# A change to a kernel

A Trainium2 kernel in raw Bass. Each change is traced through the code before it is run; then its result is given, and at the end why.

## The inputs

From the reference program:

~~~python
kernel_name = 'mk_vit_tower_cls_d4_tok_img768_r4_af86bf'
~~~

The reference program's inputs, by name, type and shape:

~~~text
x: float32 [64, 64, 64, 3]
cls_tok: float32 [1, 1, 192]
L0_tok_W: float32 [768, 192]
L0_tok_b: float32 [192]
L0_tok_pos_emb: float32 [16, 192]
L0_attn_qkv_w: float32 [576, 192]
L0_attn_qkv_b: float32 [576]
L0_attn_proj_w: float32 [192, 192]
L0_attn_proj_b: float32 [192]
L0_attn_q_norm_w: float32 [16]
L0_attn_k_norm_w: float32 [16]
L0_ffn_norm1_w: float32 [192]
L0_ffn_w_qkv: float32 [192, 1152]
L0_ffn_w_out: float32 [768, 192]
L0_ffn_norm2_w: float32 [192]
L0_ffn_w_router: float32 [192, 16]
L0_ffn_w_gate_up: float32 [16, 192, 768]
L0_ffn_w_down: float32 [16, 384, 192]
L1_attn_A_real: float32 [192, 64]
L1_attn_A_imag: float32 [192, 64]
L1_attn_B_mat: float32 [192, 64]
L1_attn_C_mat: float32 [192, 64]
L1_attn_log_delta: float32 [192]
L1_ffn_w1: float32 [768, 192]
L1_ffn_b1: float32 [768]
L1_ffn_alpha_w1: float32 [768]
L1_ffn_alpha_a1: float32 [192]
L1_ffn_w2: float32 [192, 768]
L1_ffn_b2: float32 [192]
L1_ffn_alpha_w2: float32 [192]
L1_ffn_alpha_a2: float32 [768]
L2_attn_qkv_w: float32 [576, 192]
L2_attn_qkv_b: float32 [576]
L2_attn_qkv_B: float32 [576, 192]
L2_attn_proj_w: float32 [192, 192]
L2_attn_proj_b: float32 [192]
L2_attn_proj_B: float32 [192, 192]
L2_ffn_moe0_W1: float32 [192, 768]
L2_ffn_moe0_b1: float32 [768]
L2_ffn_moe0_W2: float32 [768, 192]
L2_ffn_moe0_b2: float32 [192]
L2_ffn_A1_W: float32 [5, 192, 768]
L2_ffn_A1_b: float32 [5, 768]
L2_ffn_A2_W: float32 [5, 768, 192]
L2_ffn_A2_b: float32 [5, 192]
L2_ffn_G_W: float32 [6, 192, 2]
L2_ffn_mids: int32 [64]
L3_attn_sp_w: float32 [16, 192]
L3_attn_sp_b: float32 [16]
L3_attn_in_w: float32 [576, 192]
L3_attn_in_b: float32 [576]
L3_attn_out_w: float32 [192, 192]
L3_attn_out_b: float32 [192]
L3_attn_qw: float32 []
L3_ffn_Wg: float32 [192, 4]
L3_ffn_bg: float32 [4]
L3_ffn_W1: float32 [4, 192, 768]
L3_ffn_b1: float32 [4, 768]
L3_ffn_W2: float32 [4, 768, 192]
L3_ffn_b2: float32 [4, 192]
~~~

## The kernel

This version passes the check below. Parts that the changes do not touch are left out, as marked.

~~~python
from contextlib import ExitStack
import numpy as np
import concourse.bass as bass
from concourse import mybir
from concourse.alu_op_type import AluOpType as ALU
F32 = mybir.dt.float32
BF16 = mybir.dt.bfloat16
I32 = mybir.dt.int32
U32 = mybir.dt.uint32
ACT = mybir.ActivationFunctionType
AX_X = mybir.AxisListType.X
B = 64
NP = 16
N = NP + 1
T = B * N
D = 192
# ... lines 17 to 34 left out
KVH = 3
WD = 64
# ... lines 37 to 39 left out
NE = 16
EF = 384
NX = 4
MOE_TILES = (2 * T + NE * 127) // 128
TOP1_TILES = (T + NX * 127) // 128
MASKED = -1e30
class Env:
    def __init__(self, nc, ctx):
        self.nc, self.ctx, self.of_stage = nc, ctx, []
    def sb(self, name, shape, dt=F32):
        return self.ctx.enter_context(self.nc.sbuf_tensor(name, shape, dt))
    def keep_sem(self, name):
        return self.ctx.enter_context(self.nc.semaphore(name))
    def sem(self, name):
        self.of_stage.append(self.nc.alloc_semaphore(name))
        return self.of_stage[-1]
    def idle_products(self, n, bank):
        for _ in range(n):
# ... lines 58 to 68 left out
    def __init__(self, env, name, x, done, counts, var_banks=(1,) * NC):
        self.env, self.x, self.done, self.counts, self.var_banks = env, x, done, counts, var_banks
# ... lines 71 to 85 left out
        nc, env = self.env.nc, self.env
# ... lines 87 to 90 left out
        nc, env = self.env.nc, self.env
# ... lines 92 to 95 left out
        nc, env = self.env.nc, self.env
# ... lines 97 to 101 left out
        nc, env = self.env.nc, self.env
# ... lines 103 to 109 left out
        nc, env = self.env.nc, self.env
# ... lines 111 to 117 left out
        nc, env = self.env.nc, self.env
# ... lines 119 to 121 left out
    def overlapped(self, first, second, engine, start, stop=NC, begun=False):
# ... lines 123 to 128 left out
class Weights:
    def __init__(self, env, region, name, dram):
        self.env, self.region, self.name, self.dram = env, region, name, dram
        self.allocate()
    def sb(self, n, shape, dt=F32):
        return self.region.enter_context(self.env.nc.sbuf_tensor(f"{self.name}_{n}", shape, dt))
    def sem(self, n):
        return self.env.keep_sem(f"{self.name}_{n}")
class NarrowWeights(Weights):
    def allocate(self):
        self.wqkv, self.wo = self.sb("wqkv", [HD, 2, 3 * D]), self.sb("wo", [HD, 2, D])
        self.w_in, self.wo_in = self.sem("w_in"), self.sem("wo_in")
# ... lines 141 to 144 left out
    def load(self, sp):
        sp.dma_start(self.wqkv[:], self.dram["wqkv"]).then_inc(self.w_in, 16)
        sp.dma_start(self.wo[:], self.dram["wo"]).then_inc(self.wo_in, 16)
        if "wsp" in self.dram:
            sp.dma_start(self.wsp[:], self.dram["wsp"]).then_inc(self.wo_in, 16)
            sp.dma_start(self.gate[:, 0:1], self.dram["qw"].broadcast_to([128, 1])).then_inc(self.gate_in, 16)
class WideWeights(Weights):
    def allocate(self):
        self.wq, self.wk = self.sb("wq", [HD, 2, QH * WD]), self.sb("wk", [HD, 2, KVH * 2 * WD])
        self.wv, self.wo = self.sb("wv", [HD, 2, KVH * WD]), self.sb("wo", [128, QH // 2, D])
        self.w_in = self.sem("w_in")
    def load(self, sp):
        for n, w in (("wq", self.wq), ("wk", self.wk), ("wv", self.wv), ("wo", self.wo)):
            sp.dma_start(w[:], self.dram[n]).then_inc(self.w_in, 16)
class QuantisedWeights(Weights):
    def allocate(self):
        NF = FF // 128
        self.w1, self.w2 = self.sb("w1", [HD, 2, FF]), self.sb("w2", [128, NF, D])
        self.rows = self.sb("rows", [(FF + D) // HD, HD])
# ... lines 164 to 168 left out
        self.w_in, self.rows_in, self.m_in, self.inverse_in = (self.sem(n) for n in ("w_in", "rows_in", "m_in", "inverse_in"))
        self.inverse_dram = self.env.nc.dram_tensor(self.name + "_inverse", (FF + D,), F32).ap()
    def load(self, sp):
        d = self.dram
        sp.dma_start(self.rows[0:FF // HD], d["aw1"].rearrange("o (p f) -> (o p) f", f=HD)).then_inc(self.rows_in, 16)
        sp.dma_start(self.rows[FF // HD:], d["aw2"].rearrange("o (p f) -> (o p) f", f=HD)).then_inc(self.rows_in, 16)
        sp.dma_start(self.w1[:], d["w1"]).then_inc(self.w_in, 16)
        sp.dma_start(self.w2[:], d["w2"]).then_inc(self.w_in, 16)
        sp.dma_start(self.m1r[:], d["aa1"].broadcast_to([128, D])).then_inc(self.m_in, 16)
        sp.dma_start(self.m2r[:], d["aa2"].broadcast_to([128, FF])).then_inc(self.m_in, 16)
class ClassWeights(Weights):
    def allocate(self):
        self.w1, self.w2 = self.sb("w1", [HD, 6, 2, FF]), self.sb("w2", [128, 6, FF // 128, D])
        self.gw = self.sb("gw", [HD, 2, NCLS, 2])
        self.gw_in, self.w_in = self.sem("gw_in"), [self.sem(f"w{i}_in") for i in range(6)]
    def load(self, sp):
        sp.dma_start(self.gw[:], self.dram["gw"]).then_inc(self.gw_in, 16)
        for i in range(6):
            w1d = self.dram["p1"] if i == 0 else self.dram["e1"][i - 1]
            w2d = self.dram["p2"] if i == 0 else self.dram["e2"][i - 1]
            sp.dma_start(self.w1[:, i], w1d.rearrange("(a p) f -> p a f", p=HD)).then_inc(self.w_in[i], 16)
            sp.dma_start(self.w2[:, i], w2d.rearrange("(j p) f -> p j f", p=128)).then_inc(self.w_in[i], 16)
class RouterWeights(Weights):
    def allocate(self):
        E = self.dram["wr"].shape[2]
        self.wr, self.small_in = self.sb("wr", [HD, 2, E]), self.sem("small_in")
        if "bg" in self.dram:
            self.bg, self.b2 = self.sb("bg", [128, E]), self.sb("b2", [128, E, D])
    def load(self, sp):
        sp.dma_start(self.wr[:], self.dram["wr"]).then_inc(self.small_in, 16)
        if "bg" in self.dram:
            sp.dma_start(self.bg[:], self.dram["bg"].broadcast_to(self.bg.shape)).then_inc(self.small_in, 16)
            sp.dma_start(self.b2[:], self.dram["b2"].broadcast_to(self.b2.shape)).then_inc(self.small_in, 16)
class ExpertWeights(Weights):
    def allocate(self):
        up, down = self.dram["up"], self.dram["down"]
        self.E, rows = up.shape[0], up.shape[1]
# ... lines 206 to 213 stand in the diff
    link(V.tensor_tensor(out_re, a_re, b_re, ALU.mult))
    link(V.tensor_tensor(tmp, a_im, b_im, ALU.mult))
    link(V.tensor_tensor(out_re, out_re, tmp, ALU.subtract))
# ... lines 217 to 219 left out
class Response:
    def __init__(self, env, region, dram):
        nc = env.nc
        def sb(n, shape):
            return region.enter_context(nc.sbuf_tensor("response_" + n, shape, F32))
        self.env, self.prm_dram = env, dram["prm"]
# ... lines 226 to 245 left out
        V = nc.vector
# ... lines 247 to 249 left out
        def link(ins):
            steps[0] += 1
            ins.then_inc(self.dve_step, 1)
            dve.wait_ge(self.dve_step, steps[0])
# ... lines 254 to 283 left out
    def on_pool(self, pool, part):
        V, t, y, z, tw, sq, prm = self.env.nc.gpsimd, self.t, self.y, self.z, self.tw, self.sq, self.prm
        def link(ins):
            self.steps += 1
            ins.then_inc(self.pool_step, 1)
            pool.wait_ge(self.pool_step, self.steps)
# ... lines 290 to 316 left out
        for i, at, n in ((), ((0, 2, 1), (0, 3, 1), (1, 4, 2), (1, 6, 2), (2, 8, 4), (2, 12, 4), (3, 16, 1)))[part]:
# ... lines 318 to 322 left out
        if part == 1:
            pool.sem_inc(self.ready, 1)
    def sum_up(self, dve):
        dve.wait_ge(self.ready, 1)
        self.env.nc.vector.reduce_sum(self.env.taps[:], self.y[:], AX_X)
def stage_tokens(env, patches, w, pos, response, ahead=()):
    nc = env.nc
    with ExitStack() as ctx:
# ... lines 331 to 337 stand in the diff
        eps_ready = env.sem("eps_ready")
        ln = Norm(env, "tok_ln", env.x, placed, [2 * (c + 1) for c in range(NC)])
        block = ctx.enter_context(nc.Block())
        @block.sync
        def _(sp):
            sp.dma_start(ws[:], w).then_inc(w_in, 16)
# ... lines 344 to 354 stand in the diff
            act.dma_start(env.vec[:], env.vec_dram).then_inc(env.vec_in, 16)
            act.dma_start(posb[:], pos).then_inc(pos_in, 16)
            act.dma_start(response.prm[:], response.prm_dram).then_inc(response.prm_in, 16)
            act.dma_start(env.con[:], env.con_dram).then_inc(env.con_in, 16)
            act.wait_ge(env.vec_in, 16)
            c3 = cols(env, "cls")[0:HD, :]
            nc.scalar.activation(env.h4[:, :, :, 0], c3[:, :, None].broadcast_to([HD, 2, B]), ACT.Copy).then_inc(cls_in, 1)
            response.on_scalar(act)
            act.preload_act_table_set("natural_log_exp_and_others")
            act.wait_ge(eps_ready, 1)
            ln.overlapped(ln.square, ln.rstd, act, 0)
        @block.gpsimd
        def _(pool):
            pool.memset(zero[:], 0.0).then_inc(zero_ready, 1)
            pool.memset(env.ln_eps[:], LN_EPS)
            pool.memset(env.rms_eps[:], RMS_EPS).then_inc(eps_ready, 1)
            response.on_pool(pool, 0)
        @block.tensor
        def _(pe):
            pe.wait_ge(w_in, 16)
# ... lines 375 to 414 left out
def stage_narrow_attention(env, name, weights, rms=False, quantum=False, response=None, ahead=()):
    nc = env.nc
    x, ps = env.x, env.ps
    HP = HN + 1 if quantum else HN
    keys_on_vector = rms or quantum
    with ExitStack() as ctx:
        def sb(n, shape, dt=F32):
            return ctx.enter_context(nc.sbuf_tensor(name + "_" + n, shape, dt))
        def sem(n):
            return env.sem(name + "_" + n)
        wqkv, wo, w_in, wo_in = weights.wqkv, weights.wo, weights.w_in, weights.wo_in
# ... lines 426 to 463 left out
        maxed, shifted, expd, summed, inverted = (sem(n) for n in ("maxed", "shifted", "expd", "summed", "inverted"))
# ... lines 465 to 984 left out
    def __init__(self, env, name, src, dst, w, bank, ready_src=None, per_chunk=1):
        self.bank = env.ps[bank]
        self.env, self.src, self.dst, self.w, self.ready_src, self.per_chunk = env, src, dst, w, ready_src, per_chunk
# ... lines 988 to 993 left out
        nc, env = self.env.nc, self.env
# ... lines 995 to 1000 left out
        nc, env = self.env.nc, self.env
# ... lines 1002 to 1008 left out
        nc, env = self.env.nc, self.env
# ... lines 1010 to 1021 left out
def stage_wide_attention(env, name, weights, ahead=()):
    nc = env.nc
    x, x2, ps = env.x, env.x2, env.ps
    JQ = QH // 2
    R = JQ * N
    KC = KVH * N
    KS = KVH * SLOT
    TQK = JQ + KVH
    NT = TQK + 2
    RB = 4
    with ExitStack() as ctx:
        def sb(n, shape, dt=F32):
            return ctx.enter_context(nc.sbuf_tensor(name + "_" + n, shape, dt))
        def sem(n):
            return env.sem(name + "_" + n)
        wq, wk, wv, wo, w_in = weights.wq, weights.wk, weights.wv, weights.wo, weights.w_in
# ... lines 1038 to 1056 left out
        scored, masked, maxed, shifted, expd, summed, inverted, normed = (
# ... lines 1058 to 1070 left out
        def _(pe):
            def project(c, t):
# ... lines 1073 to 1082 left out
                if t < TQK:
                    w, at, rows = (wq, 128 * t, 128) if t < JQ else (wk, 128 * (t - JQ), 128)
                else:
                    w, at, rows = (wv, 0, 2 * WD) if t == TQK else (wv, 2 * WD, WD)
# ... lines 1087 to 1274 left out
        def _(dve):
            def swap(c, t):
# ... lines 1277 to 1279 left out
                if c == 0:
                    dve.wait_ge(swapped, r + 1)
                    nc.vector.tensor_tensor(raw[:, r % RB].rearrange("p (i n) -> p i n", n=N),
                                            ps[2 + t % 2][:, 0:CW].rearrange("p (i n) -> p i n", n=N),
                                            env.cos[:, None, :].broadcast_to([128, IC, N]), ALU.mult).then_inc(cos_done, 1)
# ... lines 1285 to 1295 left out
            def shift(g):
# ... lines 1297 to 1300 left out
                nc.vector.tensor_tensor(s[:], sc, env.causal[:, None, None, :].broadcast_to([R, 2, GI, KC]), ALU.add).then_inc(masked, 1)
                dve.wait_ge(masked, g + 1)
                nc.vector.reduce_max(mx[:], s[:], AX_X).then_inc(maxed, 1)
                dve.wait_ge(maxed, g + 1)
                nc.vector.tensor_tensor(s[:], s[:], mx[:, :, :, None].broadcast_to([R, 2, GI, KC]), ALU.subtract).then_inc(shifted, 1)
            def normalise(g):
                dve.wait_ge(expd, g + 1)
                nc.vector.reduce_sum(sm[:], s[:], AX_X).then_inc(summed, 1)
                dve.wait_ge(summed, g + 1)
                nc.vector.reciprocal(sm[:], sm[:]).then_inc(inverted, 1)
# ... lines 1311 to 1355 left out
def stage_routed_ffn(env, name, router, experts, src, E, K, TL, norm_out, load_experts=False):
    nc = env.nc
    ps = env.ps
    top2 = K == 2
    RT = 128
    NR = -(-T // RT)
    LAST = T - (NR - 1) * RT
# ... lines 1363 to 1366 left out
    KU = [HD if top2 else HD + 1, HD]
    assert TL * RT >= T * K + E * (RT - 1) - RT + 1 and TL % 2 == 0
    with ExitStack() as ctx:
        def sb(n, shape, dt=F32):
            return ctx.enter_context(nc.sbuf_tensor(name + "_" + n, shape, dt))
        def sem(n):
# ... lines 1373 to 1398 stand in the diff
            sem(n) for n in ("zeroed", "prefix_ready", "rank_ready", "slots_ready", "tiles_ready"))
        xt_ready, xt_moved, scattered = sem("xt_ready"), sem("xt_moved"), sem("scattered")
        w_ready = sem("w_ready")
# ... lines 1402 to 1408 stand in the diff
        norm_at = {}
        for c in range(NC if norm_out else 0):
# ... lines 1411 to 1413 left out
        block = ctx.enter_context(nc.Block())
        def rows(t):
            return LAST if t == NR - 1 else RT
        def wait(eng, s, value):
            if not isinstance(value, int) or value > 0:
                eng.wait_ge(s, value)
        def tiles_loop(eng, body):
            for i in range(2):
                body(i, i, 2)
            with eng.Fori(1, TL // 2 - 2) as it:
                for u in range(2):
                    body(it * 2 + u, u, 2)
            for i in range(TL - 4, TL):
                body(i, i % 2, min(2, TL - 1 - i))
        def i_half(i, p):
# ... lines 1429 to 1439 stand in the diff
            for t in range(NR):
                for a in range(2):
                    last = nc.tensor.matmul(ps[7][0:rows(t), t * E:(t + 1) * E], src[:, a, t * RT:t * RT + rows(t)], wr[:, a], start=a == 0, stop=a == 1)
# ... lines 1443 to 1452 left out
            nc.tensor.matmul(ps[6][:, NR * E:(NR + 1) * E], env.ones, before[:, NR], start=True, stop=True).then_inc(rank_ready, 1)
            def turn_x(i, p):
                pe.wait_ge(x_in[p], i_half(i, p) * 16 + 16)
                wait(pe, x_moved, i)
# ... lines 1457 to 1461 left out
            def up(i, p):
                e = expert(i)
                pe.wait_ge(w_ready, e + 1)
                pe.wait_ge(x_moved, i + 1)
                for u in range(2):
                    if top2:
                        wait(pe, hid_ready if u else acted, i - 1)
                    else:
                        wait(pe, acted, i * 2 + (u - 3))
# ... lines 1471 to 1475 left out
            def turn_hidden(i, p):
                for f in range(HF):
# ... lines 1478 to 1482 left out
                    wait(pe, h_moved, n - 1)
# ... lines 1484 to 1487 left out
            def down(i, p):
                e = expert(i)
                pe.wait_ge(h_moved, i * HF + HF)
                wait(pe, y_moved, i)
                for j in range(NH):
                    last = nc.tensor.matmul(ps[7][:, 0:D], hidt[:, p, j], wd[:, bass.ds(e, 1), j, :].rearrange("p e f -> p (e f)"),
                                            start=j == 0, stop=j == NH - 1)
                last.then_inc(down_ready, 1)
            def norm_steps(t):
# ... lines 1497 to 1503 stand in the diff
            turn_x(0, 0)
            turn_x(1, 1)
            up(0, 0)
            def body(i, p, ahead):
                if ahead >= 1:
                    up(i + 1, 1 - p)
                turn_hidden(i, p)
                if ahead >= 2:
                    turn_x(i + 2, p)
                if not isinstance(i, int) or i >= 1:
                    down(i - 1, 1 - p)
            tiles_loop(pe, body)
            down(TL - 1, 1)
            for t in range(NR):
# ... lines 1518 to 1524 stand in the diff
                    last = nc.tensor.transpose(ps[2 + t % 4][0:HD, a * RT:a * RT + rows(t)], yb[0][0:rows(t), t, a * HD:(a + 1) * HD],
                                               env.ident[0:rows(t), 0:rows(t)])
# ... lines 1527 to 1531 left out
        def _(act):
            for b in range(-(-NR // 2)):
# ... lines 1534 to 1544 stand in the diff
                wait(act, up_ready, i * 2 - 2)
                nc.scalar.activation(xf[0:HD, p].rearrange("p a r -> p (a r)"), ps[0][0:HD, 0:2 * RT], ACT.Copy).then_inc(x_moved, 1)
                if more:
                    load_x(i + 2, p)
            def nonlinear(i, p):
                for u in range(1 if top2 else 2):
                    act.wait_ge(up_ready, i * 2 + (u + 1))
                    if top2:
                        wait(act, hid_ready, i - 1)
                        nc.scalar.activation(gs[:, p], ps[2 + 2 * p][:, 0:BW], ACT.Silu).then_inc(acted, 1)
                    else:
                        wait(act, h_turned, i * HF - HF)
                        nc.scalar.activation(hid[:, p, u * BW:(u + 1) * BW], ps[2 + 2 * p + u][:, 0:BW], ACT.Gelu).then_inc(acted, 1)
            def move_hidden(i, p):
                for f in range(HF):
                    act.wait_ge(h_turned, i * HF + (f + 1))
                    wait(act, down_ready, i - 1)
                    nc.scalar.activation(hidt[:, p, 3 * f:3 * f + 3].rearrange("p j r -> p (j r)"),
                                         ps[(1, 6)[(p * HF + f) % 2]][:, 0:BW], ACT.Copy).then_inc(h_moved, 1)
            act.wait_ge(scattered, 16 * K * NR)
# ... lines 1565 to 1569 left out
            def body(i, p, ahead):
                if ahead >= 1:
                    nonlinear(i + 1, 1 - p)
                move_hidden(i, p)
                if ahead >= 2:
                    move_x(i + 2, p, not isinstance(i, int) or i + 4 < TL)
# ... lines 1576 to 1580 left out
        def _(pool):
            pool.memset(lg[:], 0.0).then_inc(zeroed, 1)
            if not top2:
                pool.wait_ge(zeroed, 1)
# ... lines 1585 to 1607 stand in the diff
            steps = [0]
            def link(ins):
                steps[0] += 1
                ins.then_inc(chain, 1)
# ... lines 1612 to 1626 stand in the diff
                logits = ps[7][0:n, lo * E:hi * E].rearrange("p (t e) -> p t e", e=E)
                if top2:
                    last = V.tensor_copy(lg[0:n, lo:hi], logits)
                else:
                    last = V.tensor_tensor(lg[0:n, lo:hi], logits, bg[0:n, None, :].broadcast_to([n, hi - lo, E]), ALU.add)
            link(last)
            link(V.reduce_max(r0[:], lg[:], AX_X))
            valid = env.valid[:, :, None].broadcast_to([RT, NR, E])
            if top2:
                V.tensor_tensor(pr[:], lg[:], over(r0), ALU.subtract).then_inc(exp_in, 1)
                dve.wait_ge(exp_out, 1)
                link(V.reduce_sum(r0[:], pr[:], AX_X))
                link(V.reciprocal(r0[:], r0[:]))
                link(V.tensor_tensor(pr[:], pr[:], over(r0), ALU.mult))
# ... lines 1641 to 1701 stand in the diff
                wait(dve, h_turned, i - 1)
                V.tensor_tensor(hid[:, p], ps[3 + 2 * p][:, 0:BW], gs[:, p], ALU.mult).then_inc(hid_ready, 1)
            def move_y(i, p):
                dve.wait_ge(down_ready, i + 1)
                wait(dve, y_out[p], i_half(i, p) * 16)
                if top2:
                    V.tensor_copy(ys[:, p], ps[7][:, 0:D]).then_inc(y_moved, 1)
# ... lines 1709 to 1714 stand in the diff
                if top2 and ahead >= 1:
# ... lines 1716 to 1721 stand in the diff
                dve.wait_ge(out_turned, t + 1)
                hc = env.h[:, :, t * RT:t * RT + rows(t)]
                V.tensor_tensor(hc, hc, ps[2 + t % 4][0:HD, 0:2 * RT].rearrange("p (a r) -> p a r", a=2)[:, :, 0:rows(t)], ALU.add)\
                    .then_inc(added, 1)
            def norm_steps(t):
                for part, c in sorted(norm_at.get(t, [])):
                    (ln.centre, ln.scale)[part](dve, c)
# ... lines 1729 to 1737 stand in the diff
                norm_steps(t - 1)
            add(NR - 1)
            norm_steps(NR - 1)
# ... lines 1741 to 1743 left out
def stage_convolution(env, name, quant, ahead=()):
    nc = env.nc
    x, ps = env.x, env.ps
# ... lines 1747 to 1750 left out
    with ExitStack() as ctx:
        def sb(n, shape, dt=F32):
            return ctx.enter_context(nc.sbuf_tensor(name + "_" + n, shape, dt))
        def sem(n):
            return env.sem(name + "_" + n)
# ... lines 1756 to 1765 left out
        def _(sp):
            quant.load(sp)
            sp.wait_ge(inverted, 1)
            sp.dma_start(quant.inverse_dram.rearrange("(p f) -> p f", f=HD), quant.rows[:]).then_inc(inverse_out, 16)
# ... lines 1770 to 1792 left out
        def _(act):
            for n, (a, j) in enumerate(work):
                nc.scalar.activation(diag[:, n], env.ident[0:HD, 0:HD], ACT.Copy, scale=env.taps[:, a, j:j + 1]).then_inc(diag_ready, 1)
            ln.overlapped(ln.square, ln.rstd, act, 0)
        @block.gpsimd
        def _(pool):
            pool.wait_ge(quant.w_in, 32)
# ... lines 1800 to 1804 left out
        def _(dve):
            V = nc.vector
            dve.wait_ge(quant.rows_in, 32)
            V.reciprocal(quant.rows[:], quant.rows[:]).then_inc(inverted, 1)
# ... lines 1809 to 1827 left out
            def link(ins):
                steps[0] += 1
                ins.then_inc(mean_step, 1)
                dve.wait_ge(mean_step, steps[0])
# ... lines 1832 to 1853 left out
def stage_quantised_ffn(env, name, weights):
    nc = env.nc
    x, ps = env.x, env.ps
    NF = FF // 128
    with ExitStack() as ctx:
        def sb(n, shape, dt=F32):
            return ctx.enter_context(nc.sbuf_tensor(name + "_" + n, shape, dt))
        def sem(n):
            return env.sem(name + "_" + n)
# ... lines 1863 to 1971 left out
def stage_class_ffn(env, name, weights, ahead=()):
    nc = env.nc
    x, ps = env.x, env.ps
# ... lines 1975 to 1981 left out
    with ExitStack() as ctx:
        def sb(n, shape, dt=F32):
            return ctx.enter_context(nc.sbuf_tensor(name + "_" + n, shape, dt))
        def sem(n):
            return env.sem(name + "_" + n)
        w1, w2, gw, gw_in, w_in = weights.w1, weights.w2, weights.gw, weights.gw_in, weights.w_in
# ... lines 1988 to 2062 left out
        def _(act):
            act.wait_ge(gw_in, 16)
            nc.scalar.activation(gwx[:].rearrange("p a n g d -> p (a n g) d"),
                                 gw[:].rearrange("p a n g -> p (a n g)")[:, :, None].broadcast_to([HD, 4 * NCLS, HD]), ACT.Copy).then_inc(gw_spread, 1)
# ... lines 2067 to 2071 left out
            nc.scalar.activation(z1[:].rearrange("p n b -> p (n b)"), ps[1][0:HD, 0:XW], ACT.Copy).then_inc(z1_moved, 1)
# ... lines 2073 to 2087 left out
        def _(dve):
            V = nc.vector
            for s in range(NPS):
# ... lines 2091 to 2095 left out
                if s == 0:
                    dve.wait_ge(z1_moved, 1)
                    z0 = ps[0][0:HD, 0:XW].rearrange("p (n b) -> p n b", b=B)
                    V.tensor_tensor(gate[:, 0], z0, z1[:], ALU.is_gt).then_inc(gates_ready, 1)
# ... lines 2100 to 2125 left out
def tiles(v):
    return np.ascontiguousarray(np.asarray(v).reshape(-1, 128).T)
COLS = {}
def slots(v):
# ... lines 2130 to 2132 left out
def pack_columns(parts):
    out, at = [], 0
# ... lines 2135 to 2143 left out
def constants():
# ... lines 2145 to 2155 left out
    cos = np.tile(np.cos(angle), (2, 1)).astype(np.float32)
    sin = np.tile(np.sin(angle) * np.where(d % 2, 1, -1)[:, None], (2, 1)).astype(np.float32)
    causal = np.full((128, KVH * N), MASKED, np.float32)
    r = np.arange(QH // 2 * N)
    kc = np.arange(KVH * N)
    seen = ((r[:, None] // N) // (QH // KVH // 2) == kc[None] // N) & (kc[None] % N <= r[:, None] % N)
    causal[:len(r)][seen] = 0.0
    ones = np.ones((128, 128), np.float32)
    earlier = np.triu(np.ones((128, 128), np.float32), 1)
# ... lines 2165 to 2174 stand in the diff
    with ctx:
        env = Env(nc, ctx)
        env.h = env.sb("h", [HD, 2, T])
        env.h4 = env.h[:, :, :].rearrange("p a (b n) -> p a b n", n=N)
        env.x = env.sb("x", [HD, 2, T])
        env.x2 = env.sb("x2", [HD, 2, T])
        env.taps = env.sb("taps", [HD, 2, N])
        env.sq = env.sb("ln_sq", [HD, 2, 2, CW])
        env.rs = env.sb("ln_rs", [HD, 2, CW])
        env.ln_eps = env.sb("ln_eps", [128, 1])
        env.rms_eps = env.sb("rms_eps", [128, 1])
        env.vec = env.sb("vec", [128, d["vec"].shape[1]])
        env.vec_dram = d["vec"]
        env.vec_in = env.keep_sem("vec_in")
        env.con = env.sb("con", [128, con_n])
        env.con_dram = d["con"]
        env.con_in = env.keep_sem("con_in")
        def con(name, rows):
            a, n = con_at[name]
            return env.con[0:rows, a:a + n]
        env.mean_w, env.head_mask, env.head_mean, env.ident = con("mean_w", HD), con("head_mask", HD), con("head_mean", HD), con("ident", 128)
# ... lines 2196 to 2203 stand in the diff
        env.ps = [env.psall[:, i, :] for i in range(8)]
        def of(name):
            return {n[len(name) + 1:]: ap for n, ap in d.items() if n.startswith(name + "_")}
        moe_router = RouterWeights(env, ctx, "moe_router", of("moe"))
# ... lines 2208 to 2216 left out
        with ExitStack() as region:
            experts = ExpertWeights(env, region, "moe", of("moe"))
            stage_routed_ffn(env, "moe", moe_router, experts, env.x2, NE, 2, MOE_TILES, norm_out=True, load_experts=True)
            env.end_stage()
        with ExitStack() as region:
# ... lines 2222 to 2234 left out
            with ExitStack() as inner:
                f3_router = RouterWeights(env, inner, "f3_router", of("f3"))
                f3 = ExpertWeights(env, inner, "f3", of("f3"))
# ... lines 2238 to 2247 left out
def prepare(inp):
# ... lines 2249 to 2298 left out
    at, con_at = 0, {}
# ... lines 2300 to 2316 left out
~~~

## The check

Each version is built for the chip and then run in the instruction-level simulator with its race detector on. The run must end, and the outputs must be finite and agree with the reference within bounds. A version can fail by a data race, a semaphore race, a deadlock, NaN or inf, wrong values, a read of memory that it has not written, or a refusal by the build. The simulator fills memory that was never written with NaN and refuses most reads of bytes that still belong to an earlier tile. The race detector takes semaphore waits and drains, with what follows from them, as order. Queue order serves between TensorE's matmuls and transposes, except in the row-tile case below; on another engine it does not order a compute instruction's write after an earlier compute instruction's read, whatever the distance. It also counts as data races, when nothing orders them, two engines on one PSUM bank and 32-partition quadrant, reads included; two matmuls from different row tiles of one tiling mode into one bank and quadrant; and two Pool instructions in which different Q7 cores both read or both write the same 16 partitions, the cores being counted from each operand's start partition. A wait on an engine's compute instruction covers its earlier compute instructions. Most reads of SBUF or PSUM bytes last written under another tensor's name are refused, padding included.

## Change 1, to the kernel above

~~~diff
--- before.py
+++ after.py
@@ -206,8 +206,8 @@
         self.wu = self.sb("wu", [rows, self.E, 2, up.shape[3]])
         self.wd = self.sb("wd", [128, self.E, down.shape[1] // 128, D])
         self.w_in = [self.sem(f"w{e}_in") for e in range(self.E)]
-    def load(self, sp):
-        for e in range(self.E):
+    def load(self, sp, some=None):
+        for e in some or range(self.E):
             sp.dma_start(self.wu[:, e], self.dram["up"][e]).then_inc(self.w_in[e], 16)
             sp.dma_start(self.wd[:, e], self.dram["down"][e].rearrange("(j p) f -> p j f", p=128)).then_inc(self.w_in[e], 16)
 def complex_product(link, V, out_re, out_im, a_re, a_im, b_re, b_im, tmp):
@@ -331,7 +331,7 @@
         px = ctx.enter_context(nc.sbuf_tensor("patch_px", [128, NC, KP, IC * NP], F32))
         ws = ctx.enter_context(nc.sbuf_tensor("patch_w", [128, KP, D], F32))
         posb = ctx.enter_context(nc.sbuf_tensor("patch_pos", [HD, 2, NP], F32))
-        zero = ctx.enter_context(nc.sbuf_tensor("slots_zeros", [128, D], F32))
+        zero = ctx.enter_context(nc.sbuf_tensor("slots_zeros", [128, D + 1], F32))
         w_in, pos_in, zero_ready = env.sem("tok_w_in"), env.sem("tok_pos_in"), env.sem("zero_ready")
         px_in = [env.sem(f"tok_px{c}_in") for c in range(NC)]
         posb_ready, embedded, cls_in, placed = (env.sem("tok_" + n) for n in ("posb_ready", "embedded", "cls_placed", "placed"))
@@ -344,11 +344,12 @@
             for c in range(NC):
                 sp.dma_start(px[:, c], patches[c]).then_inc(px_in[c], 16)
             sp.wait_ge(zero_ready, 1)
-            sp.dma_start(env.x_slots.rearrange("(t p) f -> p t f", p=128), zero[:, None, :].broadcast_to([128, MOE_TILES, D]))\
-                .then_inc(env.slots_zero, 16)
+            for slots, tiles in ((env.x_slots["moe"], MOE_TILES), (env.x_slots["f3"], TOP1_TILES)):
+                sp.dma_start(slots.rearrange("(t p) f -> p t f", p=128), zero[:, None, :].broadcast_to([128, tiles, D + 1]))\
+                    .then_inc(env.slots_zero, 16)
             for weights in ahead:
                 weights.load(sp)
-            sp.wait_ge(env.slots_zero, 16)
+            sp.wait_ge(env.slots_zero, 32)
         @block.scalar
         def _(act):
             act.preload_act_table_set("natural_log_exp_and_others")
@@ -1373,26 +1374,28 @@
             return env.sem(name + "_" + n)
         wr, wu, wd = router.wr, experts.wu, experts.wd
         chosen = sb("chosen", [RT, NR, E])
-        lg, pr, t0, t1, t2, t3 = (sb(n, [RT, NR, E]) for n in ("lg", "pr", "t0", "t1", "t2", "t3"))
+        lg, pr, t1, t2 = (sb(n, [RT, NR, E]) for n in ("lg", "pr", "t1", "t2"))
+        picked, place = sb("picked", [RT, K, NR, E]), sb("place", [RT, K, NR, E])
         before = sb("before", [RT, NR + 1, E])
-        r0, r1 = sb("r0", [RT, NR]), sb("r1", [RT, NR])
+        r0, r2 = sb("r0", [RT, NR]), sb("r2", [RT, K, NR])
         cnt = sb("cnt", [RT, 4, E])
         tile_cmp, tile_sum, tile_expert = sb("tile_cmp", [1, TL, E]), sb("tile_sum", [1, TL]), sb("tile_expert", [1, TL], I32)
         slot = sb("slot", [RT, K, NR], U32)
-        share = sb("share", [RT, 2, NR])
-        xtok = sb("xtok", [RT, NR, D])
-        xs = sb("xs", [RT, 2, D])
+        xtok = sb("xtok", [RT, K, NR, D + 1])
+        xs = sb("xs", [RT, 2, D + 1])
+        back = sb("back", [RT, TL], U32)
         xf = sb("xf", [KU[0], 2, 2, RT])
         hid = sb("hid", [RT, 2, FN])
         hidt = sb("hidt", [128, 2, NH, RT])
         ys = sb("ys", [RT, 2, D])
-        yb = [xtok] + [sb("yb", [RT, NR, D]) for _ in range(K - 1)]
+        yb = [xtok[:, k, :, 0:D] for k in range(K)]
         if top2:
-            top8 = sb("top8", [RT, NR, 8])
+            share = sb("share", [RT, 2, NR])
+            top8, at8, at = sb("top8", [RT, NR, 8]), sb("at8", [RT, NR, 8], U32), sb("at", [RT, K, NR])
             gs = sb("gs", [RT, 2, BW])
         else:
             bg, b2 = router.bg, router.b2
-        x_slots, y_slots = env.x_slots, env.y_slots
+        x_slots, y_rows, AT = env.x_slots[name], env.y_rows, MOE_TILES * 128
         small_in, w_in = router.small_in, experts.w_in
         routed, exp_in, exp_out, chain = (sem(n) for n in ("routed", "logits_shifted", "logits_exp", "router_steps"))
         zeroed, prefix_ready, rank_ready, slots_ready, tiles_ready = (
@@ -1402,7 +1405,8 @@
         x_in, y_out = [sem("x0_in"), sem("x1_in")], [sem("y0_out"), sem("y1_out")]
         x_turned, x_moved, up_ready, acted, hid_ready, h_turned, h_moved, down_ready, y_moved = (
             sem(n) for n in ("x_turned", "x_moved", "up_ready", "acted", "hid_ready", "hid_turned", "hid_moved", "down_ready", "y_moved"))
-        y_back = [sem(f"y{t}_back") for t in range(NR)]
+        y_back = [sem(f"y{b}_back") for b in range(-(-NR // 2))]
+        numbered, row_taken = sem("numbered"), sem("row_taken")
         summed, weighed, out_turned, added = sem("share_summed"), sem("weighed"), sem("out_turned"), sem("added")
         ones_ready = sem("ones_ready")
         ln = Norm(env, name + "_ln", env.x, added, [-(-(c + 1) * CW // RT) for c in range(NC)])
@@ -1429,11 +1433,29 @@
             return i // 2 if isinstance(i, int) else (i - p) // 2
         @block.sync
         def _(sp):
+            FIRST = 8
             if load_experts:
-                experts.load(sp)
-            for e in range(E):
+                experts.load(sp, range(FIRST))
+            for e in range(min(E, FIRST)):
                 sp.wait_ge(w_in[e], 32)
                 sp.sem_inc(w_ready, 1)
+            if load_experts:
+                for p in range(2):
+                    sp.wait_ge(x_in[p], 16)
+                experts.load(sp, range(FIRST, E))
+            for e in range(FIRST, E):
+                sp.wait_ge(w_in[e], 32)
+                sp.sem_inc(w_ready, 1)
+            for p in range(2):
+                sp.wait_ge(y_out[p], 16 * (TL // 2))
+            for b in range(-(-NR // 2)):
+                for k in range(K):
+                    t, n = 2 * b, min(2, NR - 2 * b)
+                    if rows(t) == RT:
+                        sp.dma_start(yb[k][:, t:t + n], y_rows[AT + k * T + t * RT:AT + k * T + (t + n) * RT, :].rearrange("(t p) d -> p t d", p=RT))\
+                            .then_inc(y_back[b], 16)
+                    else:
+                        sp.dma_start(yb[k][0:LAST, t], y_rows[AT + k * T + t * RT:AT + k * T + T, :]).then_inc(y_back[b], 16)
         @block.tensor
         def _(pe):
             pe.wait_ge(small_in, 16 if top2 else 48)
@@ -1497,7 +1519,7 @@
                 for part, c in sorted(norm_at.get(t, [])):
                     (ln.mean, ln.var)[part](pe, c)
             pe.wait_ge(tiles_ready, 1)
-            pe.wait_ge(xt_moved, -(-NR // 2))
+            pe.wait_ge(xt_moved, K * -(-NR // 2))
             pe.wait_ge(slots_ready, 1)
             if not top2:
                 pe.wait_ge(ones_ready, 1)
@@ -1518,7 +1540,7 @@
                 if top2:
                     pe.wait_ge(weighed, t + 1)
                 else:
-                    pe.wait_ge(y_back[t], 16)
+                    pe.wait_ge(y_back[t // 2], 16)
                 if t >= 4:
                     pe.wait_ge(added, t - 3)
                 for a in range(2):
@@ -1534,11 +1556,14 @@
                 act.wait_ge(xt_ready, b + 1)
                 n = rows(2 * b)
                 w = min(2, NR - 2 * b)
-                nc.scalar.activation(xtok[0:n, 2 * b:2 * b + w].rearrange("p t d -> p (t d)"), ps[1 + b][0:n, 0:w * D], ACT.Copy).then_inc(xt_moved, 1)
+                for k in range(K):
+                    nc.scalar.activation(xtok[0:n, k, 2 * b:2 * b + w, 0:D], ps[1 + b][0:n, 0:w * D].rearrange("p (t d) -> p t d", d=D), ACT.Copy)\
+                        .then_inc(xt_moved, 1)
             if top2:
                 act.wait_ge(exp_in, 1)
                 nc.scalar.activation(pr[:], pr[:], ACT.Exp).then_inc(exp_out, 1)
             def load_x(i, p):
+                wait(act, row_taken, i - 1)
                 act.dma_start(xs[:, p], x_slots[bass.ds(i * RT, RT), :]).then_inc(x_in[p], 16)
             def move_x(i, p, more):
                 act.wait_ge(x_turned, i + 1)
@@ -1585,23 +1610,20 @@
                 pool.memset(xf[HD:HD + 1], 1.0).then_inc(ones_ready, 1)
                 pool.wait_ge(ones_ready, 1)
             pool.memset(before[:, 0], 0.0).then_inc(zeroed, 1)
-            pool.wait_ge(env.slots_zero, 16)
+            pool.tensor_copy(xtok[:, :, :, D], env.row_no[:, 0:K * NR].rearrange("p (k t) -> p k t", k=K)).then_inc(numbered, 1)
+            pool.wait_ge(env.slots_zero, 32)
             pool.wait_ge(slots_ready, 1)
-            pool.wait_ge(xt_moved, -(-NR // 2))
+            pool.wait_ge(xt_moved, K * -(-NR // 2))
+            pool.wait_ge(numbered, 1)
             for t in range(NR):
                 for k in range(K):
                     nc.gpsimd.indirect_dma_start(x_slots, bass.IndirectOffsetOnAxis(ap=slot[0:rows(t), k, t:t + 1], axis=0),
-                                                 xtok[0:rows(t), t], None).then_inc(scattered, 16)
-            def body(i, p, ahead):
+                                                 xtok[0:rows(t), k, t], None).then_inc(scattered, 16)
+            for i in range(TL):
+                pool.wait_ge(row_taken, i + 1)
                 pool.wait_ge(y_moved, i + 1)
-                pool.dma_start(y_slots[bass.ds(i * RT, RT), :], ys[:, p]).then_inc(y_out[p], 16)
-            tiles_loop(pool, body)
-            for p in range(2):
-                pool.wait_ge(y_out[p], 16 * (TL // 2))
-            for t in range(NR):
-                for k in range(K):
-                    nc.gpsimd.indirect_dma_start(yb[k][0:rows(t), t], None, y_slots,
-                                                 bass.IndirectOffsetOnAxis(ap=slot[0:rows(t), k, t:t + 1], axis=0)).then_inc(y_back[t], 16)
+                nc.gpsimd.indirect_dma_start(y_rows, bass.IndirectOffsetOnAxis(ap=back[:, i:i + 1], axis=0), ys[:, i % 2], None)\
+                    .then_inc(y_out[i % 2], 16)
         @block.vector
         def _(dve):
             V = nc.vector
@@ -1612,15 +1634,8 @@
                 dve.wait_ge(chain, steps[0])
             def over(v):
                 return v[:, :, None].broadcast_to([RT, NR, E])
-            def running(a, free, width):
-                sh = 1
-                while sh < width:
-                    b = free[0]
-                    V.tensor_copy(b[..., 0:sh], a[..., 0:sh])
-                    link(V.tensor_tensor(b[..., sh:], a[..., sh:], a[..., 0:width - sh], ALU.add))
-                    a, free = b, free[1:] + free[:1]
-                    sh *= 2
-                return a
+            def flat(v):
+                return v[:].rearrange("p t e -> p (t e)")
             dve.wait_ge(zeroed, 2)
             dve.wait_ge(routed, 1)
             for lo, hi, n in ((0, NR - 1, RT), (NR - 1, NR, LAST)):
@@ -1641,61 +1656,53 @@
                 for t in range(NR):
                     last = V.max(top8[:, t], pr[:, t])
                 link(last)
-                second = top8[:, :, 1:2].broadcast_to([RT, NR, E])
-                V.tensor_tensor(t0[:], pr[:], second, ALU.is_gt)
-                link(V.tensor_tensor(t1[:], pr[:], second, ALU.is_equal))
-                link(V.reduce_sum(r1[:], t0[:], AX_X))
-                link(V.tensor_scalar(r1[:], r1[:], -1.0, 2.0, ALU.mult, ALU.add))
-                a = running(t1, [t2, t3], E)
-                link(V.tensor_tensor(a[:], a[:], over(r1), ALU.is_le))
-                link(V.tensor_tensor(a[:], a[:], t1[:], ALU.mult))
-                link(V.tensor_tensor(a[:], a[:], t0[:], ALU.add))
+                for t in range(NR):
+                    last = V.max_index(at8[:, t], top8[:, t], pr[:, t])
+                link(last)
+                link(V.tensor_copy(at[:], at8[:, :, 0:K].rearrange("p t k -> p k t")))
+                for k in range(K):
+                    last = V.tensor_tensor(picked[:, k], over(at[:, k]), env.expert_no[:, None, :].broadcast_to([RT, NR, E]), ALU.is_equal)
+                link(last)
+                link(V.tensor_tensor(t2[:], picked[:, 0], picked[:, 1], ALU.add))
+                link(V.tensor_tensor(chosen[:], t2[:], valid, ALU.mult))
             else:
                 link(V.tensor_tensor(t1[:], lg[:], over(r0), ALU.is_equal))
-                a = running(t1, [t2, t3], E)
-                link(V.tensor_scalar(a[:], a[:], 1.0, None, ALU.is_le))
-                link(V.tensor_tensor(a[:], a[:], t1[:], ALU.mult))
-            link(V.tensor_tensor(chosen[:], a[:], valid, ALU.mult))
-            for t in range(NR):
-                link(V.tensor_tensor(before[:, t + 1], before[:, t], chosen[:, t], ALU.add))
+                link(V.tensor_tensor_scan(flat(t2), env.same_expert, flat(t1), 0.0, ALU.mult, ALU.add))
+                link(V.tensor_scalar(t2[:], t2[:], 1.0, None, ALU.is_le))
+                link(V.tensor_tensor(picked[:, 0], t2[:], t1[:], ALU.mult))
+                link(V.tensor_tensor(chosen[:], picked[:, 0], valid, ALU.mult))
+            link(V.tensor_copy(t1[:].rearrange("p t e -> p (t e)").rearrange("p (e t) -> p t e", t=NR), chosen[:]))
+            link(V.tensor_tensor_scan(flat(t2), env.same_tile[:, 0:NR * E], flat(t1), 0.0, ALU.mult, ALU.add))
+            link(V.tensor_copy(before[:, 1:NR + 1], flat(t2).rearrange("p (e t) -> p t e", t=NR)))
             dve.sem_inc(prefix_ready, 1)
             if top2:
-                a = running(chosen, [t1, t2], E)
-                free = t1 if a is t2 else t2
-                link(V.tensor_scalar(a[:], a[:], 1.0, None, ALU.is_equal))
-                link(V.tensor_tensor(free[:], a[:], chosen[:], ALU.mult))
-                link(V.tensor_tensor(a[:], chosen[:], free[:], ALU.subtract))
-                choice = [free, a]
-                for k in range(2):
-                    link(V.tensor_tensor(t3[:], pr[:], choice[k][:], ALU.mult))
-                    link(V.reduce_sum(share[:, k], t3[:], AX_X))
-            else:
-                choice = [chosen]
+                link(V.tensor_copy(share[:], top8[:, :, 0:2].rearrange("p t k -> p k t")))
+                link(V.tensor_tensor(r0[:], share[:, 0], share[:, 1], ALU.add))
+                link(V.tensor_scalar(r0[:], r0[:], 1e-30, None, ALU.max))
+                link(V.reciprocal(r0[:], r0[:]))
+                link(V.tensor_tensor(share[:], share[:], r0[:, None, :].broadcast_to([RT, 2, NR]), ALU.mult))
             dve.wait_ge(rank_ready, 1)
             link(V.tensor_scalar(cnt[:, 0], ps[6][:, NR * E:(NR + 1) * E], 1.0 / RT, (RT - 1.0) / RT - 0.5 + 0.5 / RT, ALU.mult, ALU.add))
             link(V.tensor_scalar(cnt[:, 0], cnt[:, 0], ROUND, ROUND, ALU.add, ALU.subtract))
-            upto = running(cnt[:, 0], [cnt[:, 1], cnt[:, 2]], E)
+            link(V.tensor_tensor_scan(cnt[:, 1], env.ones[:, 0:E], cnt[:, 0], 0.0, ALU.mult, ALU.add))
+            upto = cnt[:, 1]
             link(V.tensor_tensor(cnt[:, 3], upto, cnt[:, 0], ALU.subtract))
             link(V.tensor_scalar(cnt[:, 3], cnt[:, 3], float(RT), None, ALU.mult))
             link(V.tensor_tensor(lg[:], ps[6][:, 0:NR * E].rearrange("p (t e) -> p t e", e=E), cnt[:, 3:4].broadcast_to([RT, NR, E]), ALU.add))
             for k in range(K):
-                link(V.tensor_tensor(t3[:], lg[:], choice[k][:], ALU.mult))
-                link(V.reduce_sum(r0[:], t3[:], AX_X))
-                link(V.tensor_copy(slot[:, k], r0[:]))
+                last = V.tensor_tensor(place[:, k], lg[:], picked[:, k], ALU.mult)
+            link(last)
+            link(V.reduce_sum(r2[:], place[:], AX_X))
+            link(V.tensor_copy(slot[:], r2[:]))
             dve.sem_inc(slots_ready, 1)
             link(V.tensor_tensor(tile_cmp[:], upto[0:1, None, :].broadcast_to([1, TL, E]),
                                  env.tile_no[:, 0:TL, None].broadcast_to([1, TL, E]), ALU.is_le))
             link(V.reduce_sum(tile_sum[:], tile_cmp[:], AX_X))
             link(V.tensor_scalar(tile_expert[:], tile_sum[:], E - 1.0, None, ALU.min))
             dve.sem_inc(tiles_ready, 1)
-            if top2:
-                V.tensor_tensor(r0[:], share[:, 0], share[:, 1], ALU.add).then_inc(summed, 1)
-                dve.wait_ge(summed, 1)
-                link(V.tensor_scalar(r0[:], r0[:], 1e-30, None, ALU.max))
-                V.reciprocal(r0[:], r0[:]).then_inc(summed, 1)
-                dve.wait_ge(summed, 2)
-                V.tensor_tensor(share[:], share[:], r0[:, None, :].broadcast_to([RT, 2, NR]), ALU.mult).then_inc(summed, 1)
-                dve.wait_ge(summed, 3)
+            def take_row(i, p):
+                dve.wait_ge(x_in[p], i_half(i, p) * 16 + 16)
+                V.tensor_tensor(back[:, bass.ds(i, 1)], xs[:, p, D:D + 1], env.slot_no[:, bass.ds(i, 1)], ALU.max).then_inc(row_taken, 1)
             def gate(i, p):
                 dve.wait_ge(acted, i + 1)
                 dve.wait_ge(up_ready, i * 2 + 2)
@@ -1709,6 +1716,8 @@
                 else:
                     e = dve.value_load(tile_expert[0:1, bass.ds(i, 1)], min_val=0, max_val=E - 1)
                     V.tensor_tensor(ys[:, p], ps[7][:, 0:D], b2[:, bass.ds(e, 1), :].rearrange("p e f -> p (e f)"), ALU.add).then_inc(y_moved, 1)
+            take_row(0, 0)
+            take_row(1, 1)
             if top2:
                 gate(0, 0)
             def body(i, p, ahead):
@@ -1716,6 +1725,8 @@
                     gate(i + 1, 1 - p)
                 if not isinstance(i, int) or i >= 1:
                     move_y(i - 1, 1 - p)
+                if ahead >= 2:
+                    take_row(i + 2, p)
             tiles_loop(dve, body)
             move_y(TL - 1, 1)
             def add(t):
@@ -1729,9 +1740,9 @@
             for t in range(NR):
                 if top2:
                     n = rows(t)
-                    dve.wait_ge(y_back[t], 32)
+                    dve.wait_ge(y_back[t // 2], 32)
                     V.tensor_scalar(yb[0][0:n, t], yb[0][0:n, t], share[0:n, 0, t:t + 1], None, ALU.mult).then_inc(summed, 1)
-                    dve.wait_ge(summed, 4 + t)
+                    dve.wait_ge(summed, t + 1)
                     V.scalar_tensor_tensor(yb[0][0:n, t], yb[1][0:n, t], share[0:n, 1, t:t + 1], yb[0][0:n, t], ALU.mult, ALU.add).then_inc(weighed, 1)
                 if t >= 1:
                     add(t - 1)
@@ -2165,10 +2176,16 @@
     valid = np.ones((128, -(-T // 128)), np.float32)
     valid[T % 128 or 128:, -1] = 0
     tile_no = np.tile(np.arange(MOE_TILES, dtype=np.float32), (128, 1))
+    NR = -(-T // 128)
+    row_no = (np.arange(128)[:, None] + np.arange(2 * NR)[None] % NR * 128 + np.arange(2 * NR)[None] // NR * T + MOE_TILES * 128).astype(np.float32)
+    slot_no = (np.arange(128)[:, None] + 128 * np.arange(MOE_TILES)[None]).astype(np.float32)
+    expert_no = np.tile(np.arange(NE, dtype=np.float32), (128, 1))
+    same_tile = np.tile((np.arange(NE * NR) % NR != 0).astype(np.float32), (128, 1))
+    same_expert = np.tile((np.arange(NX * NR) % NX != 0).astype(np.float32), (128, 1))
     image_mask = (np.arange(128)[:, None] // SLOT == np.arange(4)[None]).astype(np.float32)
     conj = np.where(np.arange(128) % SLOT < QB, 1, -1).astype(np.float32)[:, None]
     slot_sum = ((np.arange(128)[:, None] // SLOT == np.arange(128)[None] // SLOT) & (np.arange(128)[:, None] % SLOT < 2 * QB)).astype(np.float32)
-    return [("earlier", earlier), ("valid", valid), ("tile_no", tile_no), ("ones", ones), ("image_mask", image_mask), ("conj", conj), ("slot_sum", slot_sum), ("cos", cos), ("sin", sin), ("causal", causal),
+    return [("earlier", earlier), ("valid", valid), ("tile_no", tile_no), ("row_no", row_no), ("slot_no", slot_no), ("expert_no", expert_no), ("same_tile", same_tile), ("same_expert", same_expert), ("ones", ones), ("image_mask", image_mask), ("conj", conj), ("slot_sum", slot_sum), ("cos", cos), ("sin", sin), ("causal", causal),
             ("mean_w", mean_w), ("head_mask", head_mask), ("head_mean", head_mean), ("ident", ident)]
 def build(nc, d, out, con_at, con_n):
     ctx = ExitStack()
@@ -2196,8 +2213,11 @@
         env.ones, env.image_mask, env.conj = con("ones", 128), con("image_mask", 128), con("conj", 128)
         env.slot_sum = con("slot_sum", 128)
         env.earlier, env.valid, env.tile_no = con("earlier", 128), con("valid", 128), con("tile_no", 1)
-        env.x_slots = nc.dram_tensor("x_slots", (MOE_TILES * 128, D), F32).ap()
-        env.y_slots = nc.dram_tensor("y_slots", (MOE_TILES * 128, D), F32).ap()
+        env.row_no, env.slot_no, env.expert_no = con("row_no", 128), con("slot_no", 128), con("expert_no", 128)
+        env.same_tile, env.same_expert = con("same_tile", 128), con("same_expert", 128)
+        env.x_slots = {"moe": nc.dram_tensor("moe_x_slots", (MOE_TILES * 128, D + 1), F32).ap(),
+                       "f3": nc.dram_tensor("f3_x_slots", (TOP1_TILES * 128, D + 1), F32).ap()}
+        env.y_rows = nc.dram_tensor("y_rows", (MOE_TILES * 128 + 2 * T, D), F32).ap()
         env.slots_zero = env.keep_sem("slots_zero")
         env.cos, env.sin, env.causal = con("cos", 128), con("sin", 128), con("causal", QH // 2 * N)
         env.psall = ctx.enter_context(nc.psum_tensor("banks", [128, 8, 512], F32))
~~~

### Trace

1. Hunks in order.
- `ExpertWeights.load` gains `some`.
- `slots_zeros` becomes D+1 wide. Two zeroing DMAs fill `moe_x_slots` and `f3_x_slots`; `slots_zero` reaches 32.
- Routed-stage tensors: t0, t3 and r1 go. `picked`, `place`, `r2`, `back`, `at8` and `at` come. `xtok` is [RT,K,NR,D+1], `xs` is D+1 wide, and `yb[k]` is a view of `xtok`.
- `y_back` is one semaphore per pair of tiles; `numbered` and `row_taken` are new.
- SP loads experts in two parts and reads `y_rows` back.
- PE and Pool wait for K·5 on `xt_moved`. ACT copies K times. `load_x` waits on `row_taken`.
- Pool writes row numbers and scatters y by `back`.
- DVE: scans replace `running`, `max_index` picks experts, `take_row` is new, `summed` is recounted.
- Five constants and the DRAM tensors.

2. Numbers: T=1088, NR=9, LAST=64. MOE_TILES=4208//128=32 and TOP1_TILES=1596//128=12. AT=4096, and `y_rows` has 4096+2176=6272 rows.

3. Zeroing. `zero[:]` is memset over all 193 columns, and SP waits `zero_ready`. The DMAs write 32 and 12 tiles of [128,193]. Two increments of 16 give 32; SP and Pool wait for the full 32. The loop names `slots` and `tiles` are local to that closure. Every byte of both slot tensors is defined before a partial scatter.

4. Row numbers. `row_no` column c holds p + (c%9)·128 + (c//9)·1088 + 4096, and the `(k t)` view matches that order. Pool copies it to `xtok[:, :, :, D]`; ACT writes columns 0:D only, so the bytes are disjoint. Could a scatter read column D early? `pool.wait_ge(numbered, 1)` closes it. ACT increments `xt_moved` K times for each of 5 banks: 10 or 5, as PE and Pool expect. In the f3 stage the `xf[HD:HD+1]` memset starts at another partition, but `ones_ready` is waited before the next Pool instructions. The new copy and the `before` memset both start at partition 0, so the cores coincide. Which wait orders `con_in` before Pool's read stands in lines left out; the copy sits several blocks after that load.

5. top2 routing. `V.max` over 16 values is linked. `max_index` takes `top8` and unchanged `pr` and gives U32 `at8`; both inputs start at partition 0. `at` [RT,2,9] is a converting copy. `picked[:, k]` compares against expert_no 0..15. Padding rows have 16 equal probabilities; does that harm anything? `chosen` is multiplied by `valid`, and `slot` of the padding rows is not used, since the scatter takes `0:rows(t)`. Share k comes from `top8` column k, the same order as `picked[:, k]`, and is divided by the sum of the two, as before.

6. Scans. For f3, `same_expert` has 36 entries, zero where index%4==0, on the (t e) layout: the running count restarts per token. `is_le 1` times t1 keeps the first maximum. For the prefix, t1 is filled at e·9+t, `same_tile` is zero where index%9==0, and the result is the inclusive sum over t. It goes to `before[:, 1:10]`; `before[:, 0]` is Pool's memset, covered by `zeroed` 2. For f3, `same_tile[:, 0:36]` fits. `cnt[:, 1]` is a scan with ones over E. The scans have equal flat shapes on input and output. Each dependent step goes through `link`, including the overwrites of t1 and t2.

7. Slots. `place[:, k]` is written for both k and the last is linked, which covers the earlier one. `r2` [RT,K,NR] is reduced from a pattern with three free dims, then copied to `slot`. `upto[0:1, None, :]` on `cnt[:, 1]` is [1,1,E], as needed.

8. `take_row`. i=0: wait `x_in[0]`≥16, read `xs[:,0,192]`, write `back[:,0]`, `row_taken`=1. i=1: `x_in[1]`≥16, `row_taken`=2. Body i takes i+2. At it=13, u=1, i=27 and row 29 is taken; tail bodies 28 and 29 have ahead 2 and take 30 and 31. Total 32. An occupied slot gives 4096 or more; an empty one holds 0 and max gives 128i+p, below 4096. All destinations are distinct and in range. The f3 slots have their own zeroed tensor, so no moe row number is left there.

9. Is `xs` overwritten before DVE reads it? `load_x(i+2, p)` waits `row_taken` i+1, meaning takes 0..i are done. For i+2=2 that is 1. The PE read is ordered by the `x_turned` wait in `move_x`. This closes the write-after-read.

10. Deadlock around the new wait? ACT body i, `move_x(i+2)`, loads i+4 after `row_taken` i+3, which is take i+2, at the end of DVE body i. That stands behind `move_y(i-1)`, which needs PE `down(i-1)` in PE body i. PE there needs `turn_x(i+2)`: its load was issued in ACT body i-2, and the `x_moved` it needs came in ACT body i-1. `down(i-1)` needs hidden moved in ACT body i-1. None needs ACT's blocked load. With i=0: take 2 needs `load_x(2)`, which needs only `row_taken` 1. `gate(i+1)` needs `nonlinear(i+1)`, first in ACT body i. Pool tile i needs take i and `y_moved` i+1, while DVE needs `y_out` of tile i-2 only. No cycle.

11. SP weights. Experts 0–7 load, then 16 on each `x_in`, then 8–15. Tiles 0 and 1 reach SBUF after `scattered`, before any `up`. The printed chain to the scatter does not wait on `w_ready`. Lines 1565–1569 are left out, but the `x_in` loads cannot need an expert to be useful to PE. Only the first load can meet ≥16: the second on one parity follows it. For E=4, `min(E, FIRST)` is 4 and the second range is empty.

12. Read back. Pool scatters `ys[:, i%2]` after `y_moved` i+1 and `row_taken` i+1. SP waits 16·16=256 on each `y_out` (96 for f3): the full increment, which the Trainium skill's DMA page (DMA: Bandwidth & Descriptors) names as the only proof of landing. Then b=0..3 read 256 rows per k and b=4 reads 64 rows from AT+kT+1024. All real rows were written once. `xtok` was last read by scatters that ACT awaited before loading x, so SP's writes are ordered by that chain. DVE waits 32 per pair and PE 16 for f3: both are the full count.

13. `summed`: the old three increments are gone, and the wait is now t+1, with one increment per t. `share` is ready through `link`. `y_rows` is reused in f3 only after `y_back` was awaited by the consumers in moe.

14. Space in moe: h, x and x2 take 26112. Expert weights take 98304+36864. New locals come to about 37.6 KB, and norm scratch and constants to about 11 KB if CW is 272. That is near 210,000 of about 212,800 bytes, without `vec`. The constants among lines 17–34 and the width of `vec` are left out, so the byte total cannot be formed. Growth is about 2.7 KB: con +984, picked and place against t0 and t3 +1152, at8, at, back and small ones. It remains a risk of refusal, not a finding.

15. Weighing: no fault was found on the printed lines. The riskiest new access is DVE's read of column D in `xs` against ACT's reload; `wait(act, row_taken, i - 1)` closes it. The remaining doubts are SBUF room and operand rules of `max_index`, for which the Trainium skill gives no rule that is broken here. The forecast is a pass.

Verdict before the run: it passes the check (chance of passing: 80 in 100).

### Result

The version passed the check.

## Why change 1 passed

A near version failed with a data race:

~~~text
RaceCondition: Single-core race (core 0)
WRITE(y_rows) without proper synchronization with prior op WRITE(y_rows) that updates moe_y1_out to 16, but this WRITE only waited on moe_y1_out >= 0 since its last clear or decrement (4 increments before that are not counted). Both are SDMA packets (numbered per (queue, engine) ring, over the whole run, in the order their producers registered them): prior is packets on SWDGE queue 0 (qPoolDynamic) engines 6,7,8,9,10,11,12,13,14,15 (#19 on engine 0); current is packets on SWDGE queue 0 (qPoolDynamic) engines 8,9,10,11,12,13,14,15 (#20 on engine 0): the two DMAs spray these bytes over their eng [cut]
[cut]
~~~

From that version to this one (the hunks that bear on the fault; 2 others are left out):

~~~diff
--- before.py
+++ after.py
@@ -367,6 +367,5 @@
         @block.gpsimd
         def _(pool):
-            pool.memset(zero[:, 0:D], 0.0)
-            pool.memset(zero[:, D:D + 1], 2.0 * T).then_inc(zero_ready, 1)
+            pool.memset(zero[:], 0.0).then_inc(zero_ready, 1)
             pool.memset(env.ln_eps[:], LN_EPS)
             pool.memset(env.rms_eps[:], RMS_EPS).then_inc(eps_ready, 1)
@@ -1454,8 +1453,8 @@
                     t, n = 2 * b, min(2, NR - 2 * b)
                     if rows(t) == RT:
-                        sp.dma_start(yb[k][:, t:t + n], y_rows[k * T + t * RT:k * T + (t + n) * RT, :].rearrange("(t p) d -> p t d", p=RT))\
+                        sp.dma_start(yb[k][:, t:t + n], y_rows[AT + k * T + t * RT:AT + k * T + (t + n) * RT, :].rearrange("(t p) d -> p t d", p=RT))\
                             .then_inc(y_back[b], 16)
                     else:
-                        sp.dma_start(yb[k][0:LAST, t], y_rows[k * T + t * RT:k * T + T, :]).then_inc(y_back[b], 16)
+                        sp.dma_start(yb[k][0:LAST, t], y_rows[AT + k * T + t * RT:AT + k * T + T, :]).then_inc(y_back[b], 16)
         @block.tensor
         def _(pe):
@@ -1704,5 +1703,5 @@
             def take_row(i, p):
                 dve.wait_ge(x_in[p], i_half(i, p) * 16 + 16)
-                V.tensor_copy(back[:, bass.ds(i, 1)], xs[:, p, D:D + 1]).then_inc(row_taken, 1)
+                V.tensor_tensor(back[:, bass.ds(i, 1)], xs[:, p, D:D + 1], env.slot_no[:, bass.ds(i, 1)], ALU.max).then_inc(row_taken, 1)
             def gate(i, p):
                 dve.wait_ge(acted, i + 1)
@@ -2179,5 +2178,6 @@
     tile_no = np.tile(np.arange(MOE_TILES, dtype=np.float32), (128, 1))
     NR = -(-T // 128)
-    row_no = (np.arange(128)[:, None] + np.arange(2 * NR)[None] % NR * 128 + np.arange(2 * NR)[None] // NR * T).astype(np.float32)
+    row_no = (np.arange(128)[:, None] + np.arange(2 * NR)[None] % NR * 128 + np.arange(2 * NR)[None] // NR * T + MOE_TILES * 128).astype(np.float32)
+    slot_no = (np.arange(128)[:, None] + 128 * np.arange(MOE_TILES)[None]).astype(np.float32)
     expert_no = np.tile(np.arange(NE, dtype=np.float32), (128, 1))
     same_tile = np.tile((np.arange(NE * NR) % NR != 0).astype(np.float32), (128, 1))
@@ -2214,9 +2214,9 @@
         env.slot_sum = con("slot_sum", 128)
         env.earlier, env.valid, env.tile_no = con("earlier", 128), con("valid", 128), con("tile_no", 1)
-        env.row_no, env.expert_no = con("row_no", 128), con("expert_no", 128)
+        env.row_no, env.slot_no, env.expert_no = con("row_no", 128), con("slot_no", 128), con("expert_no", 128)
         env.same_tile, env.same_expert = con("same_tile", 128), con("same_expert", 128)
         env.x_slots = {"moe": nc.dram_tensor("moe_x_slots", (MOE_TILES * 128, D + 1), F32).ap(),
                        "f3": nc.dram_tensor("f3_x_slots", (TOP1_TILES * 128, D + 1), F32).ap()}
-        env.y_rows = nc.dram_tensor("y_rows", (2 * T + 1, D), F32).ap()
+        env.y_rows = nc.dram_tensor("y_rows", (MOE_TILES * 128 + 2 * T, D), F32).ap()
         env.slots_zero = env.keep_sem("slots_zero")
         env.cos, env.sin, env.causal = con("cos", 128), con("sin", 128), con("causal", QH // 2 * N)
~~~

The easiest break is the scatter of `ys` into `y_rows`. Pool waits only for `row_taken` and `y_moved`. Through the DVE's `y_out` wait, that orders tile i after tile i-2 but not after tile i-1, so neighbouring scatters overlap and must name different rows.

In the near version `zero[:, D:D + 1]` held `2.0 * T`, so `tensor_copy` sent every empty slot to row 2176, the last of 2177. The message fits: the prior write brings `moe_y1_out` to 16, so it is tile 1, and the current one had waited only for 0. It is likely tile 2. Empty slots within one DMA also repeated that row.

Here empty slots hold 0. The line `V.tensor_tensor(back[:, bass.ds(i, 1)], xs[:, p, D:D + 1], env.slot_no[:, bass.ds(i, 1)], ALU.max)` gives them 128i+p, at most 4095 and used once. Real rows start at 4096 and end at 6271, inside the 6272 rows, and the read back starts at `AT`.

The message supplies the rule that two unordered writes of the same DRAM bytes are a race. The Trainium skill's DMA page (DMA: Bandwidth & Descriptors) says nothing orders DMAs across the 16 engines, and asks for unique indices within one scatter. The discarded row was never read back.

The trace in hindsight. Step 8 decided it: "All destinations are distinct and in range", with empty slots below 4096 and real rows from 4096. It did not say that neighbouring scatters run unordered, which is why distinctness matters, and the last step ranked the `xs` reload above it. Steps 4 and 11 leaned on left-out lines for `con_in` and for what ACT does before the loop. The result settles these under the simulator, together with the SBUF room of step 14 and the build's acceptance of `max_index`. The chip is not run.

To carry over. When a gather by slot becomes a scatter by row, check where padding entries write: scatters with no wait between them need distinct rows even if the rows are never read.
